# A change to a kernel

A Trainium2 kernel in Tile for eight cores. Each change is traced through the code before it is run; then its result is given, and at the end why.

## The inputs

From the reference program:

~~~python
kernel_name = 'mk_sandwich_d1_jaxref_r8_62fee7'
~~~

The reference program's inputs, by name, type and shape, before any split over the cores:

~~~text
L0_attn_x: bfloat16 [32, 256, 128]
L0_attn_Wq: bfloat16 [128, 1024]
L0_attn_Wk: bfloat16 [128, 1024]
L0_attn_Wv: bfloat16 [128, 1024]
L0_attn_Wo: bfloat16 [1024, 128]
L0_attn_Wf: bfloat16 [128, 16]
L0_attn_bf: bfloat16 [16]
L0_attn_Wg: bfloat16 [128, 1024]
L0_attn_qnw: bfloat16 [1024]
L0_attn_knw: bfloat16 [1024]
L0_attn_onw: bfloat16 [64]
L0_attn_kconv_w: bfloat16 [1024, 4]
L0_attn_vconv_w: bfloat16 [1024, 4]
L0_ffn_n1_w: bfloat16 [128]
L0_ffn_n2_w: bfloat16 [128]
L0_ffn_wq: bfloat16 [128, 128]
L0_ffn_wk: bfloat16 [128, 128]
L0_ffn_wv: bfloat16 [128, 128]
L0_ffn_wo: bfloat16 [128, 128]
L0_ffn_qn_w: bfloat16 [8]
L0_ffn_kn_w: bfloat16 [8]
L0_ffn_gate_w: bfloat16 [4, 128]
L0_ffn_e0_up: bfloat16 [256, 128]
L0_ffn_e0_down: bfloat16 [128, 256]
L0_ffn_e1_w1: bfloat16 [256, 128]
L0_ffn_e1_w2: bfloat16 [256, 128]
L0_ffn_e1_down: bfloat16 [128, 256]
L0_ffn_e2_l1: bfloat16 [256, 128]
L0_ffn_e2_l2: bfloat16 [256, 256]
L0_ffn_e2_l3: bfloat16 [256, 256]
L0_ffn_e2_l4: bfloat16 [128, 256]
L0_ffn_e3_down: bfloat16 [128, 128]
L0_ffn_e3_up: bfloat16 [256, 128]
L0_ffn_e3_out: bfloat16 [128, 256]
~~~

## The kernel

This version passes the check below. Parts that the changes do not touch are left out, as marked.

~~~python
import concourse.tile as tile
import concourse.bass as bass
from concourse import mybir
from concourse.masks import make_identity
BF = mybir.dt.bfloat16
F32 = mybir.dt.float32
F16 = mybir.dt.float16
I32 = mybir.dt.int32
AF = mybir.ActivationFunctionType
OP = mybir.AluOpType
AX = mybir.AxisListType
def input_shard_spec():
    return {"L0_attn_x": (("core_a", "core_b", "hbm"), None, None)}
def kernel(tc, ins, outs):
    nc = tc.nc
    I = {k.replace("L0_", ""): v[(slice(None),) * len(v.shape)] for k, v in ins.items()}
    out_ap = outs[0][:, :, :]
    V, S, G, T = nc.vector, nc.scalar, nc.gpsimd, nc.tensor
    mm = T.matmul
    from contextlib import ExitStack
    es = ExitStack()
    W = es.enter_context(tc.sbuf_pool(name="w", bufs=1))
    P = es.enter_context(tc.sbuf_pool(name="persist", bufs=1))
    R = es.enter_context(tc.sbuf_pool(name="rot", bufs=2))
    PS = es.enter_context(tc.psum_pool(name="ps", bufs=1))
    def pst(dt=F32, shape=(128, 512)):
        return PS.tile(list(shape), dt, name="t1t", tag="t1", bufs=1)
    def pst2(dt=F32, shape=(128, 512)):
        return PS.tile(list(shape), dt, name="t2t", tag="t2", bufs=1)
    def pS():
        return PS.tile([128, 2, 512], F32, name="St", tag="S", bufs=2)
    def po():
        return PS.tile([128, 2, 256], F32, name="oT", tag="oT", bufs=1)
    def pacc(shape=(48, 512)):
        return PS.tile(list(shape), F32, name="acc", tag="acc", bufs=1)
    nosync = mybir.DependencyInfo(mybir.DependencyClass.NoSync, mybir.DependencyReason.DATA)
    table = [None, []]
    def phase(name):
        p = S.preload_act_table_set(name)
        for i in table[1]:
            tc.add_manual_dep(p.ins, i.ins.name, nosync, reason="table order")
        table[0], table[1] = p, []
    def act(out, in_, func, **kw):
        i = S.activation(out, in_, func, **kw)
        if func not in (AF.Square, AF.Copy, AF.Identity) and table[0] is not None:
            tc.add_manual_dep(i.ins, table[0].ins.name, nosync, reason="table order")
            table[1].append(i)
        return i
    uid = [0]
    def nm(s):
        uid[0] += 1
        return f"{s}{uid[0]}"
    def rsqrt(out, v, shape, pool=None):
        pool = pool or R
        n = nm("rs")
        y = pool.tile(shape, F32, name=n + "y", tag="rsy%d" % (shape[-1] * (shape[1] if len(shape) > 2 else 1)))
        t = pool.tile(shape, F32, name=n + "t", tag="rst%d" % (shape[-1] * (shape[1] if len(shape) > 2 else 1)))
        V.tensor_single_scalar(t[:].bitcast(I32), v.bitcast(I32), 1, op=OP.logical_shift_right)
        V.tensor_scalar(y[:].bitcast(I32), t[:].bitcast(I32), -1.0, float(0x5F3759DF), op0=OP.mult, op1=OP.add)
        for it in range(3):
            V.tensor_mul(t[:], y[:], y[:])
            V.scalar_tensor_tensor(t[:], t[:], -0.5, v, op0=OP.mult, op1=OP.mult)
            dst = out if it == 2 else y[:]
            V.scalar_tensor_tensor(dst, t[:], 1.5, y[:], op0=OP.add, op1=OP.mult)
    ident = W.tile([128, 128], BF, name="ident")
# ... lines 66 to 76 left out
    negh = W.tile([128, 128], F32, name="negh")
    G.memset(negh[:], -0.5)
    G.tensor_tensor(trih[:], tri[:], negh[:], op=OP.add)
    epst = W.tile([128, 3], F32, name="epst")
    for i, v in enumerate([1e-5, 1.1920929e-07, 1e-6]):
        G.memset(epst[:, i:i + 1], v)
    s1f = W.tile([128, 16], F32, name="s1f")
    gm = W.tile([128, 3], F32, name="gm")
    V.tensor_reduce(s1f[:], ident[:].rearrange("p (g h) -> p h g", h=16), axis=AX.X, op=OP.add)
    V.tensor_reduce(gm[:, 0:2], ident[:].rearrange("p (a b) -> p a b", b=64)[:, :, 0:32], axis=AX.X, op=OP.add)
    V.tensor_add(gm[:, 0:1], gm[:, 0:1], gm[:, 1:2])
    V.tensor_reduce(gm[:, 1:2], ident[:].rearrange("p (a c h) -> p a c h", c=2, h=16)[:, :, 1, :], axis=AX.XY, op=OP.add)
    V.tensor_scalar_mul(gm[:, 1:2], gm[:, 1:2], -1.0)
    V.tensor_scalar(gm[:, 2:3], gm[:, 0:1], -1.0, None, op0=OP.add)
    s1g = W.tile([128, 16], F32, name="s1g")
    V.tensor_scalar_mul(s1g[:], s1f[:], gm[:, 0:1])
    seld = W.tile([128, 16, 256], F16, name="seld")
    S.copy(seld[:, :, 0:128], s1g[:].unsqueeze(2).to_broadcast([128, 16, 128]))
    S.copy(seld[:, :, 128:256], s1f[:].unsqueeze(2).to_broadcast([128, 16, 128]))
# ... lines 96 to 102 stand in the diff
    G.memset(selA[:], 0.0)
    for m in range(8):
# ... lines 105 to 116 stand in the diff
    V.tensor_copy(bsi[64:128, 1, :], bsr[64:128, :])
    bsz = W.tile([128, 8, 2, 64], BF, name="bsz")
    for a in range(2):
        S.copy(bsz[:, :, a, :], bsi[:, a, :].unsqueeze(2).to_broadcast([128, 8, 64]))
    blk8 = W.tile([128, 16, 8], BF, name="blk8")
    blkt = W.tile([128, 16, 8], BF, name="blkt")
    G.affine_select(blkt[:], ones[:].rearrange("p (a b) -> p a b", b=8), pattern=[[-8, 16], [0, 8]], compare_op=OP.is_ge, fill=0.0, base=0, channel_multiplier=1)
    G.affine_select(blk8[:], blkt[:], pattern=[[8, 16], [0, 8]], compare_op=OP.is_ge, fill=0.0, base=7, channel_multiplier=-1)
    spx = W.tile([128, 2, 8, 2, 4, 16], F32, name="spx", tag="spx")
    G.memset(spx[:], 0.0)
    ld = nc.sync.dma_start
    x_sb = P.tile([128, 8, 128], BF, name="x_sb")
    ld(out=x_sb[:], in_=I["attn_x"].flatten_outer_dims().rearrange("(j p) c -> p j c", p=128))
    wqg = W.tile([128, 2, 1024], BF, name="wqg", tag="wqg")
    wkv = W.tile([128, 2, 1024], BF, name="wkv", tag="wkv")
    wq, wg = wqg[:, 0, :], wqg[:, 1, :]
    wk, wv = wkv[:, 0, :], wkv[:, 1, :]
    wf = W.tile([128, 16], BF, name="wf")
    wo = W.tile([128, 8, 128], BF, name="wo")
    ld(out=wf[:], in_=I["attn_Wf"])
    bfb = W.tile([128, 16], BF, name="bfb")
    ld(out=bfb[:], in_=I["attn_bf"].unsqueeze(0).to_broadcast([128, 16]))
    ld(out=wq, in_=I["attn_Wq"])
    kcb = W.tile([128, 1024, 4], BF, name="kcb", tag="kcb")
    vcb = W.tile([128, 1024, 4], BF, name="vcb", tag="vcb")
    ld(out=wk, in_=I["attn_Wk"])
    ld(out=kcb[:], in_=I["attn_kconv_w"].unsqueeze(0).to_broadcast([128, 1024, 4]))
# ... lines 144 to 153 stand in the diff
    n1c = W.tile([128, 1], BF, name="n1c")
    n2c = W.tile([128, 1], BF, name="n2c")
    ld(out=n1c[:], in_=I["ffn_n1_w"].unsqueeze(1))
    ld(out=n2c[:], in_=I["ffn_n2_w"].unsqueeze(1))
    qk8 = W.tile([128, 2], BF, name="qk8")
    ld(out=qk8[:, 0:1], in_=I["ffn_qn_w"].unsqueeze(0).to_broadcast([16, 8]))
    ld(out=qk8[:, 1:2], in_=I["ffn_kn_w"].unsqueeze(0).to_broadcast([16, 8]))
    ld(out=wo[:], in_=I["attn_Wo"].rearrange("(m p) c -> p m c", p=128))
    nat = W.tile([128, 33, 128], BF, name="nat", tag="nat")
    items = []
    def load_nat(name, ap, rows, cols):
        slots = {}
        nr, ncol = rows // 128, cols // 128
        base = len(items)
# ... lines 168 to 171 left out
        ld(out=nat[:, base:base + nr * ncol, :].rearrange("p (r c) f -> p r (c f)", r=nr),
           in_=ap.rearrange("(r p) f -> p r f", p=128))
        return slots
    sl = {}
# ... lines 176 to 179 left out
        sl[n] = load_nat(n, I["ffn_" + n], r, c)
    nitem = len(items)
    g4 = W.tile([4, 128], BF, name="g4")
    ld(out=g4[:], in_=I["ffn_gate_w"])
    def stats(src_tiles, mv):
        for j, s in enumerate(src_tiles):
            st = R.tile([128, 6], F32, name=nm("bn"), tag="bn", bufs=4)
# ... lines 187 to 198 left out
    xT = P.tile([128, 4, 264], F16, name="xT", tag="xT")
    V.memset(xT[:], 0.0)
    tp = pst(F16, (128, 8, 128))
    for j in range(8):
        T.transpose(tp[:, j, :], xh[:, j, :], id16[:])
    V.tensor_copy(xT[:, :, 8:264], tp[:].rearrange("p (b k) t -> p b (k t)", k=2))
    def xtile(j, sh=0):
        b, k = divmod(j, 2)
        return xT[:, b, 8 + 128 * k - sh:8 + 128 * k - sh + 128]
    gp = pst(F32, (128, 8, 16))
    for j in range(8):
        mm(gp[:, j, :], xtile(j), wf[:], start=True, stop=True)
    z = P.tile([128, 8, 16], F32, name="z")
    V.tensor_tensor(z[:], gp[:], bfb[:].unsqueeze(1).to_broadcast([128, 8, 16]), op=OP.add)
    sp = P.tile([128, 8, 16], F32, name="sp")
    phase("softplus")
    act(sp[:], z[:], AF.Softplus, scale=-1.0)
    phase("silu_and_others")
    wkj = W.tile([128, 4, 1024], F16, name="wkj", tag="wkj")
    wvj = W.tile([128, 4, 1024], F16, name="wvj", tag="wvj")
    for t in range(4):
# ... lines 220 to 240 stand in the diff
            mm(p[:, hf, :], wq[:, 128 * m:128 * m + 128], xT[:, 2 * hf:2 * hf + 2, 8:264], start=True, stop=True)
        S.copy(qraw[:, m, 0:512], p[:, 0, :])
        V.tensor_copy(qraw[:, m, 512:1024], p[:, 1, :])
        sqsum(qraw[:, m, :], 0, m)
    for m in range(8):
        p = pS()
        for hf in range(2):
            for t in range(4):
                mm(p[:, hf, :], wkj[:, t, 128 * m:128 * m + 128], xT[:, 2 * hf:2 * hf + 2, 5 + t:261 + t], start=(t == 0), stop=(t == 3))
# ... lines 250 to 271 stand in the diff
    lb = P.tile([128, 8, 128], F16, name="lb")
    sx = lambda w, j: spx[:, w, j].rearrange("p a g h -> p (a g h)")
    for g2 in range(2):
        U = pst(F32, (128, 4, 128))
        for jj in range(4):
            j = 4 * g2 + jj
            mm(U[:, jj, :], sx(0, j), trih[:], start=True, stop=(j % 2 == 1))
            if j % 2 == 0:
                mm(U[:, jj, :], sx(1, j), negh[:], start=False, stop=False)
                mm(U[:, jj, :], sx(1, j + 1), negh[:], start=False, stop=True)
        lh = R.tile([128, 512], F16, name=nm("lh"), tag="lh", bufs=1)
        Uf = U[:].rearrange("p a b -> p (a b)")
        V.tensor_copy(lh[:], Uf)
        V.scalar_tensor_tensor(lb[:, 4 * g2:4 * g2 + 4, :].rearrange("p a b -> p (a b)"), lh[:], gm[:, 1:2], Uf, op0=OP.mult, op1=OP.add)
    wT = W.tile([128, 33, 128], F16, name="wT")
    for g0 in range(0, nitem, 8):
        n = min(8, nitem - g0)
        tp = pst(BF, (128, 8, 128))
        for i in range(n):
            T.transpose(tp[:, i, :], nat[:, g0 + i, :], ident[:])
# ... lines 292 to 294 left out
    gT = W.tile([128, 4], F16, name="gT")
# ... lines 296 to 304 left out
    for n in ["wo", "e0_down", "e1_down", "e2_l4", "e3_out"]:
        for c in range(1 if n == "wo" else 2):
            V.memset(wT[:, sl[n][(0, c)], 0:32], 0.0)
    onf = W.tile([128, 1], F32, name="onf")
    V.tensor_copy(onf[:], onc[:])
    wo16 = W.tile([128, 8, 128], F16, name="wo16")
    V.tensor_scalar_mul(wo16[:], wo[:], onf[:])
    kmk = W.tile([128, 4], F32, name="kmk")
    V.scalar_tensor_tensor(kmk[:, 0:1], qk8[:, 0:1], float(8 ** -0.5), qk8[:, 1:2], op0=OP.mult, op1=OP.mult)
    hm = W.tile([128, 4, 4, 1], F32, name="hm")
    G.memset(hm[:], 1.0)
    hm2 = W.tile([128, 4, 4], F32, name="hm2")
    G.affine_select(hm2[:], hm[:].rearrange("p a b c -> p a (b c)"), pattern=[[-32, 4], [-8, 4]], compare_op=OP.is_ge, fill=0.0, base=0, channel_multiplier=1)
    hm3 = W.tile([128, 4, 4], F32, name="hm3")
    G.affine_select(hm3[:], hm2[:], pattern=[[32, 4], [8, 4]], compare_op=OP.is_ge, fill=0.0, base=7, channel_multiplier=-1)
    kms = W.tile([128, 4], F32, name="kms")
    V.tensor_reduce(kms[:], hm3[:].rearrange("p a b -> p b a"), axis=AX.X, op=OP.add)
    V.tensor_scalar_mul(kms[:], kms[:], kmk[:, 0:1])
    phase("silu_and_others")
    for j in range(8):
        p = pS()
        for hf in range(2):
# ... lines 327 to 346 stand in the diff
    def arsqrt(out, var, ei, scale=1.0, shape=None):
# ... lines 348 to 353 stand in the diff
        yield
        act(out, t[:], AF.Exp, scale=-0.5)
        yield
    class Bt:
        pass
    B = [Bt() for _ in range(4)]
    def pmask(St):
        for i in range(2):
            mm(St[:, i, 0:384].rearrange("p (k t) -> p k t", t=128)[:, 0:3:2, :], ident[:], mneg[:].unsqueeze(1).to_broadcast([128, 2, 128]),
               start=True, stop=False, skip_group_check=True)
    def two(m):
        return [(i, slice(64 * i, 64 * i + 64)) for i in range(2)]
    def a_qk(b, m):
        j0, j1, t0 = 2 * b, 2 * b + 1, 256 * b
        if m == 0:
            B[b].og = W.tile([128, 8, 256], F32, name=nm("og"), tag=("nat", "spx")[b % 2])
            B[b].PT = {}
        St = pS()
        pmask(St)
        for i, rows in two(m):
            mm(St[:, i, 0:256], kraw[rows, m, t0:t0 + 128], qraw[rows, m, t0:t0 + 256], start=False, stop=False, skip_group_check=True)
        for i, rows in two(m):
            mm(St[:, i, 0:256], lb[rows, j0, :], seld[rows, 2 * m + i, :], start=False, stop=True, skip_group_check=True)
        for i, rows in two(m):
            mm(St[:, i, 256:384], kraw[rows, m, t0 + 128:t0 + 256], qraw[rows, m, t0 + 128:t0 + 256], start=False, stop=False, skip_group_check=True)
        for i, rows in two(m):
            mm(St[:, i, 256:384], lb[rows, j1, :], seld[rows, 2 * m + i, 0:128], start=False, stop=True, skip_group_check=True)
        PT = B[b].PT[m] = R.tile([128, 2, 384], BF, name=nm("PT"), tag="PTa", bufs=4)
        act(PT[:], St[:, :, 0:384], AF.Exp)
    def a_av(b, m):
        j0, j1, t0 = 2 * b, 2 * b + 1, 256 * b
        if m == 0:
            B[b].acc = pacc((128, 512))
        if m % 2 == 0:
            B[b].o = po()
        acc, PT = B[b].acc, B[b].PT[m]
        o = B[b].o[:, m % 2, :]
        for i, rows in two(m):
            mm(o[rows, 0:256], vs[:, j0, 128 * m + 64 * i:128 * m + 64 * i + 64], PT[:, i, 0:256], start=True, stop=False)
        for i, rows in two(m):
            mm(o[rows, 128:256], vs[:, j1, 128 * m + 64 * i:128 * m + 64 * i + 64], PT[:, i, 256:384], start=False, stop=True)
        for i, rows in two(m):
            mm(acc[rows, 256:512], selz[:, m].rearrange("p a b -> p (a b)"), PT[:, i, 0:256], start=(m == 0), stop=False, skip_group_check=True)
        for i, rows in two(m):
            mm(acc[rows, 384:512], selz[:, m].rearrange("p a b -> p (a b)"), PT[:, i, 256:384], start=False, stop=False, skip_group_check=True)
        if m % 2 == 0:
            return
        sq = B[b].sq = R.tile([128, 2, 256], BF, name=nm("osq"), tag="osq")
        act(sq[:], B[b].o[:], AF.Square)
        V.tensor_mul(B[b].og[:, m - 1:m + 1, :], B[b].o[:], gs[:, m - 1:m + 1, t0:t0 + 256])
# ... lines 404 to 410 stand in the diff
        act(z2[:], acc[:, 256:512], AF.Square, scale=1e-3)
        yield
        V.tensor_add(z2[:], z2[:], acc[:, 0:256])
        yield
        rf = R.tile([128, 256], F32, name=nm("rfz"), tag="rfz", bufs=1)
        yield from arsqrt2(rf[:], z2[:], None, 1.0, [128, 256])
        rb = R.tile([128, 256], BF, name=nm("rb"), tag="rb")
# ... lines 418 to 423 stand in the diff
            for i in range(2):
                mm(rp[:, i, :], bsz[:, 2 * c + i].rearrange("p a d -> p (a d)"), rb[:], start=True, stop=True)
            yield
            V.tensor_mul(og2[:, 2 * c:2 * c + 2, :], og[:, 2 * c:2 * c + 2, :], rp[:])
        yield
        ap_ = pst(F32, (128, 2, 128))
        for k in range(2):
            for m in range(8):
                mm(ap_[:, k, :], og2[:, m, 128 * k:128 * k + 128], wo16[:, m, :], start=(m == 0), stop=(m == 7))
        yield
        mv = R.tile([128, 2, 2], F32, name=nm("mv"), tag="mv")
# ... lines 435 to 441 stand in the diff
        yield
        mv2 = R.tile([128, 2, 2], F32, name=nm("mv2"), tag="mv2")
        stats([x1[:, j0 + k, :] for k in range(2)], mv2)
        yield
        va = R.tile([128, 4], F32, name=nm("va"), tag="va")
# ... lines 447 to 459 stand in the diff
        for k in range(2):
            V.tensor_scalar(x2[:, k, :], x1[:, j0 + k, :], mv2[:, k, 0:1], r2[:, k:k + 1], op0=OP.subtract, op1=OP.mult)
        yield
        tp = pst(F16, (128, 2, 128))
        for k in range(2):
            T.transpose(tp[:, k, :], hb[:, k, :], id16[:])
        yield
        hT = R.tile([128, 2, 128], F16, name=nm("hT"), tag="hT")
        V.tensor_copy(hT[:], tp[:])
        yield
        s0 = sl["wq"][(0, 0)]
        p = pst(F32, (128, 2, 256))
        for w in range(2):
            mm(p[:, w, :], wT[:, s0 + w, :], hT[:].rearrange("p a b -> p (a b)"), start=True, stop=True)
        yield
        qk = R.tile([128, 2, 256], F16, name=nm("qk"), tag="qk")
        V.tensor_copy(qk[:], p[:])
        yield
        pv = pst(F32, (128, 2, 128))
        for k in range(2):
            mm(pv[:, k, :], hT[:, k, :], wT[:, s0 + 2, :], start=True, stop=True)
        yield
        V.tensor_copy(v9[:, j0:j0 + 2, :, 0:8], pv[:].rearrange("p k (h d) -> p k h d", d=8))
        sqk = R.tile([128, 512], BF, name=nm("sqk"), tag="kb")
        qkf = qk[:].rearrange("p a b -> p (a b)")
        V.tensor_mul(sqk[:], qkf, qkf)
        yield
# ... lines 487 to 492 stand in the diff
        qT = B[b].qT = R.tile([128, 2, 256], F16, name=nm("qT"), tag="qT")
        V.tensor_mul(qT[:].rearrange("p a b -> p (a b)"), qkf, rk2[:])
        kT = B[b].kT = R.tile([128, 4, 256], F16, name=nm("kT"), tag="sq")
        for jj in range(4):
            V.tensor_scalar_mul(kT[:, jj, :], qT[:, 1, :], kms[:, jj:jj + 1])
    def f_qk(b, u):
        jj, ip = divmod(u, 2)
        qT, kT = B[b].qT, B[b].kT
        if u == 0:
            B[b].PF = {}
        PT = B[b].PF[u] = R.tile([128, 2, 384], BF, name=nm("PTf"), tag="PTf", bufs=3)
        St = pS()
        rr_ = [(i, 32 * (2 * ip + i), slice(32 * (2 * ip + i), 32 * (2 * ip + i) + 32)) for i in range(2)]
        pmask(St)
        for i, r0, rows in rr_:
            mm(St[:, i, 0:256], kT[rows, jj, 0:128], qT[rows, 0, 0:256], start=False, stop=True, skip_group_check=True, tile_position=(r0, 0))
        for i, r0, rows in rr_:
            mm(St[:, i, 256:384], kT[rows, jj, 128:256], qT[rows, 0, 128:256], start=False, stop=True, skip_group_check=True, tile_position=(r0, 0))
        act(PT[:], St[:, :, 0:384], AF.Exp)
    def f_av(b, u):
        jj, ip = divmod(u, 2)
        j0, j1 = 2 * b, 2 * b + 1
        if u == 0:
            B[b].o2 = PS.tile([128, 2, 16, 9], F32, name=nm("o2"), tag="t2", bufs=1)
        o2, PT = B[b].o2, B[b].PF[u]
        for i in range(2):
            h = 4 * (2 * ip + i) + jj
            mm(o2[:, 0, h, :], PT[:, i, 0:128], v9[:, j0, h, :], start=True, stop=True)
            mm(o2[:, 1, h, :], PT[:, i, 128:256], v9[:, j0, h, :], start=True, stop=False)
# ... lines 522 to 528 stand in the diff
        V.tensor_tensor(ao[:], o2[:, :, :, 0:8], rz2[:].unsqueeze(3).to_broadcast([128, 2, 16, 8]), op=OP.mult)
        yield
        tp = pst2(F16, (128, 2, 128))
        for k in range(2):
            T.transpose(tp[:, k, :], ao[:, k].rearrange("p h d -> p (h d)"), id16[:])
        yield
        aoT = R.tile([128, 2, 128], F16, name=nm("aoT"), tag="aoT")
        V.tensor_copy(aoT[:], tp[:])
        yield
        p = pst2(F32, (128, 2, 128))
# ... lines 539 to 545 stand in the diff
        V.tensor_mul(va[:], mv3[:, :, 0], mv3[:, :, 0])
# ... lines 547 to 553 stand in the diff
        yield
        tp = pst2(F16, (128, 2, 128))
        for k in range(2):
            T.transpose(tp[:, k, :], xf[:, k, :], id16[:])
        yield
        V.tensor_copy(xfT[:, j0:j0 + 2, :], tp[:])
    def run(g, n):
        for _ in range(n):
            if g is None:
                return None
            try:
                next(g)
# ... lines 566 to 644 stand in the diff
            for c in range(nin):
                mm(p[:, r, :], wT[:, sl[name][(r, c)], :], src(c, hf), start=(c == 0), stop=(c == nin - 1))
        d = dst[:, 0:nout, 512 * hf:512 * hf + 512]
        if func is None:
            V.scalar_tensor_tensor(d, p[:, 0:nout, :], 0.5, s1[:, 0:nout, 512 * hf:512 * hf + 512], op0=OP.mult, op1=OP.mult)
        elif func == AF.Silu:
            act(d, p[:, 0:nout, :], AF.Tanh, scale=0.5)
            V.scalar_tensor_tensor(d, d, 1.0, p[:, 0:nout, :], op0=OP.add, op1=OP.mult)
        else:
# ... lines 654 to 698 stand in the diff
~~~

## The check

Each version is built for the chip and then run in the instruction-level simulator with its race detector on. The run must end, and the outputs must be finite and agree with the reference within bounds. A version can fail by a data race, a semaphore race, a deadlock, NaN or inf, wrong values, a read of memory that it has not written, or a refusal by the build. The simulator fills memory that was never written with NaN and refuses most reads of bytes that still belong to an earlier tile. Tile gives a tile its slot at its first write; tiles of one tag take their slots in the order in which the code first writes them, while other ready work may be reordered; a deadlock over slots is found when the kernel is built.

## Change 1, to the kernel above

~~~diff
--- before.py
+++ after.py
@@ -96,7 +96,7 @@
     selm = W.tile([128, 8 * 32], BF, name="selm")
     selA = W.tile([128, 8, 2, 8, 8], BF, name="selA")
     selz = W.tile([128, 8, 8, 8], BF, name="selz")
-    V.memset(selm[:], 0.0)
+    G.memset(selm[:], 0.0)
     V.memset(selm[0:64, 0::34], 1.0)
     V.memset(selm[64:128, 1::34], 1.0)
     G.memset(selz[:], 0.0)
@@ -105,12 +105,12 @@
         G.memset(selz[:, m, :, m:m + 1], 1.0)
         G.memset(selA[0:64, m, 0, :, m:m + 1], 1.0 / 64)
         G.memset(selA[64:128, m, 1, :, m:m + 1], 1.0 / 64)
-    one48 = W.tile([48, 64], F16, name="one48")
-    G.memset(one48[:], 1.0)
-    bsel = W.tile([48, 16, 64], F16, name="bsel")
-    G.affine_select(bsel[:], one48[:].unsqueeze(1).to_broadcast([48, 16, 64]), pattern=[[1, 16], [0, 64]], compare_op=OP.is_equal, fill=0.0, base=32, channel_multiplier=-1)
     bsr = W.tile([128, 8], F32, name="bsr")
     V.tensor_reduce(bsr[:], ident[:].rearrange("p (a g m) -> p m a g", g=4, m=8)[:, :, :, 0], axis=AX.X, op=OP.add)
+    s32 = W.tile([128, 16], F32, name="s32")
+    V.tensor_reduce(s32[:], ident[:].rearrange("p (a g h) -> p h a g", g=2, h=16)[:, :, :, 0], axis=AX.X, op=OP.add)
+    wsel = W.tile([128, 64], F16, name="wsel")
+    G.memset(wsel[:], 1.0)
     bsi = W.tile([128, 2, 8], F32, name="bsi")
     V.memset(bsi[:], 0.0)
     V.tensor_copy(bsi[0:64, 0, :], bsr[0:64, :])
@@ -144,10 +144,11 @@
     ld(out=wv, in_=I["attn_Wv"])
     ld(out=wg, in_=I["attn_Wg"])
     ld(out=vcb[:], in_=I["attn_vconv_w"].unsqueeze(0).to_broadcast([128, 1024, 4]))
-    qn16 = W.tile([16, 64], BF, name="qn16")
-    kn16 = W.tile([16, 64], BF, name="kn16")
-    ld(out=qn16[:], in_=I["attn_qnw"].rearrange("(h d) -> h d", d=64))
-    ld(out=kn16[:], in_=I["attn_knw"].rearrange("(h d) -> h d", d=64))
+    qn16 = W.tile([48, 64], BF, name="qn16")
+    kn16 = W.tile([48, 64], BF, name="kn16")
+    for a in range(2):
+        ld(out=qn16[32 * a:32 * a + 16], in_=I["attn_qnw"].rearrange("(h d) -> h d", d=64))
+        ld(out=kn16[32 * a:32 * a + 16], in_=I["attn_knw"].rearrange("(h d) -> h d", d=64))
     onc = W.tile([128, 1], BF, name="onc")
     for i in range(2):
         ld(out=onc[64 * i:64 * i + 64, :], in_=I["attn_onw"].unsqueeze(1))
@@ -220,21 +221,22 @@
         (V if t < 2 else G).tensor_tensor(wkj[:, t, :], wk, kcb[:, :, t], op=OP.mult)
     for t in range(4):
         G.tensor_tensor(wvj[:, t, :], wv, vcb[:, :, t], op=OP.mult)
-    qk16 = W.tile([16, 64], F16, name="qk16")
-    V.scalar_tensor_tensor(qk16[:], qn16[:], 0.125, kn16[:], op0=OP.mult, op1=OP.mult)
-    G.affine_select(bsel[0:16], qk16[:].unsqueeze(1).to_broadcast([16, 16, 64]), pattern=[[1, 16], [0, 64]],
-                    compare_op=OP.is_equal, fill=0.0, base=0, channel_multiplier=-1)
+    for a in range(2):
+        rows = slice(32 * a, 32 * a + 16)
+        V.scalar_tensor_tensor(wsel[rows], qn16[rows], 0.125, kn16[rows], op0=OP.mult, op1=OP.mult)
+    bsel = W.tile([128, 16, 64], F16, name="bsel")
+    G.tensor_tensor(bsel[:], s32[:].unsqueeze(2).to_broadcast([128, 16, 64]), wsel[:].unsqueeze(1).to_broadcast([128, 16, 64]), op=OP.mult)
     qraw = P.tile([128, 8, 1024], F16, name="qraw", tag="big1")
     kraw = P.tile([128, 8, 1024], F16, name="kraw", tag="big2")
     gs = P.tile([128, 8, 1024], F16, name="gs")
     vs = P.tile([128, 8, 1024], F16, name="vs")
-    ss = [PS.tile([48, 512], F32, name="ss0", tag="acc", bufs=1), PS.tile([48, 512], F32, name="ss1", tag="t2", bufs=1)]
+    ssb = pacc((128, 512))
     def sqsum(src, w, m):
         sq = R.tile([128, 1024], BF, name=nm("sq"), tag="sq")
         V.tensor_mul(sq[:], src, src)
-        n = 32 - 16 * w
         for hf in range(2):
-            mm(ss[hf][32 * w:32 * w + n, :], selm[:, 32 * m:32 * m + n], sq[:, 512 * hf:512 * hf + 512], start=(m == 0), stop=(m == 7))
+            g = 32 * (2 * w + hf)
+            mm(ssb[g:g + 32, :], selm[:, 32 * m:32 * m + 32], sq[:, 512 * hf:512 * hf + 512], start=(m == 0), stop=(m == 7))
     for m in range(8):
         p = pS()
         for hf in range(2):
@@ -250,22 +252,24 @@
         act(kraw[:, m, :], p[:].rearrange("p a b -> p (a b)"), AF.Silu)
         sqsum(kraw[:, m, :], 1, m)
     phase("natural_log_exp_and_others")
-    lnr2 = W.tile([48, 2, 1024], F32, name="lnr2", tag="kcb")
-    lnr = lnr2[:, 0, :]
-    r16 = lnr2[:, 1, 0:512].bitcast(F16)
-    for hf in range(2):
-        c = slice(512 * hf, 512 * hf + 512)
-        act(lnr[:, c], ss[hf][:], AF.Ln, bias=epst[0:48, 2:3], scale=1.0 / 64)
-        act(r16[:, c], lnr[:, c], AF.Exp, scale=-0.5)
-    def qknorm(hf, m):
-        c = slice(512 * hf, 512 * hf + 512)
-        pq, pk = pst(), pst2()
-        for w, p in enumerate((pq, pk)):
-            mm(p[:], bsel[32 * w:32 * w + 16, 2 * m:2 * m + 2, :], r16[32 * w:32 * w + 16, c], start=True, stop=True)
-        V.tensor_mul(qraw[:, m, c], qraw[:, m, c], pq[:])
-        kb = R.tile([128, 512], F16, name=nm("kb"), tag="kb")
-        S.copy(kb[:], pk[:])
-        V.tensor_mul(kraw[:, m, c], kraw[:, m, c], kb[:])
+    lnr2 = W.tile([128, 1024], F32, name="lnr2", tag="kcb")
+    r16 = lnr2[:, 512:768].bitcast(F16)
+    act(lnr2[:, 0:512], ssb[:], AF.Ln, bias=epst[:, 2:3], scale=1.0 / 64)
+    act(r16, lnr2[:, 0:512], AF.Exp, scale=-0.5)
+    phase("silu_and_others")
+    def qknorm(m):
+        ps4 = [pst(), pst2(), po(), pacc((128, 512))]
+        for g, p in enumerate(ps4):
+            d = p[:].rearrange("p a b -> p (a b)") if g == 2 else p[:]
+            mm(d, bsel[32 * g:32 * g + 16, 2 * m:2 * m + 2, :], r16[32 * g:32 * g + 16, :], start=True, stop=True, tile_position=(32 * g, 0))
+        for hf in range(2):
+            c = slice(512 * hf, 512 * hf + 512)
+            V.tensor_mul(qraw[:, m, c], qraw[:, m, c], ps4[hf][:])
+        for hf in range(2):
+            c = slice(512 * hf, 512 * hf + 512)
+            kb = R.tile([128, 512], F16, name=nm("kb"), tag="kb")
+            S.copy(kb[:], ps4[2][:].rearrange("p a b -> p (a b)") if hf == 0 else ps4[3][:])
+            V.tensor_mul(kraw[:, m, c], kraw[:, m, c], kb[:])
     for w in range(2):
         for a in range(2):
             V.tensor_copy(spx[:, w, :, a, 2 * w:2 * w + 2, :], sp[:].unsqueeze(2).to_broadcast([128, 8, 2, 16]))
@@ -327,20 +331,18 @@
             for t in range(4):
                 mm(p[:, hf, :], xtile(j, 3 - t), wvj[:, t, 512 * hf:512 * hf + 512], start=(t == 0), stop=(t == 3))
         act(vs[:, j, :], p[:].rearrange("p a b -> p (a b)"), AF.Silu)
-        if j >= 1:
-            qknorm(0, j - 1)
+        if j % 2 == 1:
+            qknorm(j // 2)
     for m in range(8):
         p = pS()
         for hf in range(2):
             mm(p[:, hf, :], wg[:, 128 * m:128 * m + 128], xT[:, 2 * hf:2 * hf + 2, 8:264], start=True, stop=True)
         act(gs[:, m, :], p[:].rearrange("p a b -> p (a b)"), AF.Silu)
-        if m == 0:
-            qknorm(0, 7)
-        qknorm(1, m)
+        if m % 2 == 0:
+            qknorm(4 + m // 2)
     phase("natural_log_exp_and_others")
     x1 = W.tile([128, 8, 128], F32, name="x1", tag="wqg")
     x3 = W.tile([128, 8, 128], F32, name="x3", tag="wkv")
-    x2a = W.tile([128, 8, 128], F32, name="x2a", tag="vcb")
     xfT = P.tile([128, 8, 128], F16, name="xfT")
     v9 = P.tile([128, 8, 16, 9], F16, name="v9")
     V.memset(v9[:, :, :, 8:9], 1.0)
@@ -348,6 +350,8 @@
         t = R.tile(shape, F32, name=nm("ars"), tag="ars%d" % shape[-1], bufs=1 if shape[-1] > 64 else 2)
         act(t[:], var, AF.Ln, bias=epst[0:shape[0], ei:ei + 1] if ei is not None else 0.0, scale=scale)
         act(out, t[:], AF.Exp, scale=-0.5)
+    def psqrt(out, var, eps):
+        G.tensor_scalar(out, var, eps, -0.5, op0=OP.add, op1=OP.pow)
     def arsqrt2(out, var, ei, scale=1.0, shape=None):
         t = R.tile(shape, F32, name=nm("ars"), tag="ars%d" % shape[-1], bufs=1 if shape[-1] > 64 else 2)
         act(t[:], var, AF.Ln, bias=epst[0:shape[0], ei:ei + 1] if ei is not None else 0.0, scale=scale)
@@ -404,7 +408,7 @@
     def a_ss(b, m):
         for i in range(2):
             mm(B[b].acc[:, 0:256], selA[:, m - 1 + i].rearrange("p a g m -> p (a g m)"), B[b].sq[:, i, :], start=False, stop=(m == 7 and i == 1), skip_group_check=True)
-    def a_tail(b):
+    def a_tail1(b):
         j0 = 2 * b
         og, acc = B[b].og, B[b].acc
         z2 = R.tile([128, 256], F32, name=nm("z2"), tag="z2", bufs=1)
@@ -418,6 +422,7 @@
         V.tensor_copy(rb[:], rf[:])
         V.scalar_tensor_tensor(rb[:], rb[:], gm[:, 2:3], rf[:], op0=OP.mult, op1=OP.add)
         yield
+        yield "mid"
         og2 = W.tile([128, 8, 256], F16, name=nm("og2"), tag="wkj")
         for c in range(4):
             rp = pst(F32, (128, 2, 256))
@@ -435,7 +440,8 @@
         stats([ap_[:, k, :] for k in range(2)], mv)
         yield
         ra = R.tile([128, 2], F32, name=nm("ra"), tag="ra")
-        yield from arsqrt2(ra[:], mv[:, :, 1], 0, 1.0, [128, 2])
+        psqrt(ra[:], mv[:, :, 1], 1e-5)
+        yield
         for k in range(2):
             V.tensor_scalar(x1[:, j0 + k, :], ap_[:, k, :], mv[:, k, 0:1], ra[:, k:k + 1], op0=OP.subtract, op1=OP.mult)
         V.tensor_add(x1[:, j0:j0 + 2, :], x1[:, j0:j0 + 2, :], x_sb[:, j0:j0 + 2, :])
@@ -447,13 +453,14 @@
         V.tensor_scalar_add(va[:, 0:2], mv2[:, :, 1], 1e-5)
         V.reciprocal(va[:, 2:4], va[:, 0:2])
         V.tensor_mul(va[:, 2:4], va[:, 2:4], mv2[:, :, 1])
-        V.tensor_scalar_add(va[:, 2:4], va[:, 2:4], 1.1920929e-07)
         yield
         r2 = R.tile([128, 4], F32, name=nm("r2"), tag="r2")
-        yield from arsqrt2(r2[:], va[:], None, 1.0, [128, 4])
+        psqrt(r2[:, 0:2], mv2[:, :, 1], 1e-5)
+        psqrt(r2[:, 2:4], va[:, 2:4], 1.1920929e-07)
+        yield
         rr = R.tile([128, 2], F32, name=nm("rr"), tag="rr")
         V.tensor_mul(rr[:], r2[:, 0:2], r2[:, 2:4])
-        x2 = B[b].x2 = x2a[:, j0:j0 + 2, :]
+        x2 = x3[:, j0:j0 + 2, :]
         hb = R.tile([128, 2, 128], F16, name=nm("hb"), tag="hb")
         for k in range(2):
             V.tensor_scalar(hb[:, k, :], x1[:, j0 + k, :], mv2[:, k, 0:1], rr[:, k:k + 1], op0=OP.subtract, op1=OP.mult)
@@ -487,6 +494,7 @@
         ms = pst()
         mm(ms[:], blk8[:].rearrange("p a b -> p (a b)"), sqk[:], start=True, stop=True)
         yield
+        yield "late"
         rk2 = R.tile([128, 512], F16, name=nm("rk2"), tag="rk2")
         yield from arsqrt2(rk2[:], ms[:], 1, 0.125, [128, 512])
         yield
@@ -522,7 +530,7 @@
             mm(o2[:, 1, h, :], PT[:, i, 256:384], v9[:, j1, h, :], start=False, stop=True)
     def f_tail(b):
         j0 = 2 * b
-        o2, x2 = B[b].o2, B[b].x2
+        o2 = B[b].o2
         ao = R.tile([128, 2, 16, 8], F16, name=nm("ao"), tag="ao")
         rz2 = R.tile([128, 2, 16], F32, name=nm("rz2"), tag="rz2")
         V.reciprocal(rz2[:], o2[:, :, :, 8])
@@ -539,7 +547,7 @@
         for k in range(2):
             mm(p[:, k, :], aoT[:, k, :], wT[:, sl["wo"][(0, 0)], :], start=True, stop=True)
         yield
-        V.tensor_add(x3[:, j0:j0 + 2, :], x2, p[:])
+        V.tensor_add(x3[:, j0:j0 + 2, :], x3[:, j0:j0 + 2, :], p[:])
         mv3 = R.tile([128, 2, 2], F32, name=nm("mv3"), tag="mv3")
         stats([x3[:, j0 + k, :] for k in range(2)], mv3)
         va = R.tile([128, 2], F32, name=nm("va"), tag="vb")
@@ -547,7 +555,8 @@
         V.tensor_add(va[:], va[:], mv3[:, :, 1])
         yield
         r3 = R.tile([128, 2], F32, name=nm("r3"), tag="r3")
-        yield from arsqrt2(r3[:], va[:], 1, 1.0, [128, 2])
+        psqrt(r3[:], va[:], 1.1920929e-07)
+        yield
         xf = R.tile([128, 2, 128], F16, name=nm("xf"), tag="xf")
         for k in range(2):
             V.tensor_scalar_mul(xf[:, k, :], x3[:, j0 + k, :], r3[:, k:k + 1])
@@ -566,79 +575,60 @@
             except StopIteration:
                 return None
         return g
-    if True:
-        for r in range(7):
-            ha, hf_ = r < 4, 0 <= r - 2 < 4
-            t1 = a_tail(r - 1) if 0 <= r - 1 < 4 else None
-            t2 = f_tail(r - 3) if 0 <= r - 3 < 4 else None
-            fq = fv = 0
-            nf = [0, 0, 1, 1, 1, 1, 2, 2] if ha else [1] * 8
-            if not ha and t2 is not None:
-                t2 = run(t2, 99)
-            for k in range(9):
-                if k < 8 and ha:
-                    a_qk(r, k)
-                t2 = run(t2, 3)
-                t1 = run(t1, 2)
-                if hf_ and k < 8:
-                    for _ in range(nf[k]):
-                        f_qk(r - 2, fq)
-                        fq += 1
-                if ha and k >= 1:
-                    a_av(r, k - 1)
-                t1 = run(t1, 2)
-                if hf_ and k >= 2:
-                    t2 = run(t2, 99)
-                    while fv < fq - (1 if k < 8 else 0):
-                        f_av(r - 2, fv)
-                        fv += 1
-                if ha and k >= 2 and k % 2 == 0:
-                    a_ss(r, k - 1)
-            run(t1, 99)
-            run(t2, 99)
-    gl = pst(F32, (128, 8, 4))
-    for j in range(8):
-        mm(gl[:, j, :], xfT[:, j, :], gT[:], start=True, stop=True)
-    lg = P.tile([128, 8, 4], F32, name="lg")
-    V.tensor_scalar(lg[:], gl[:], 3.4028235e38, -3.4028235e38, op0=OP.min, op1=OP.max)
-    mx = P.tile([128, 8], F32, name="mx")
-    V.tensor_reduce(mx[:], lg[:], axis=AX.X, op=OP.max)
-    ex = P.tile([128, 8, 4], F32, name="ex")
-    V.tensor_tensor(ex[:], lg[:], mx[:].unsqueeze(2).to_broadcast([128, 8, 4]), op=OP.subtract)
-    act(ex[:], ex[:], AF.Exp)
-    phase("gelu_and_others")
+    def drain(g):
+        for _ in g:
+            pass
+    def a_units(b, us):
+        for u in us:
+            a_qk(b, u)
+            if u >= 1:
+                a_av(b, u - 1)
+            if u >= 2 and u % 2 == 0:
+                a_ss(b, u - 1)
+            if u == 7:
+                a_av(b, 7)
+                a_ss(b, 7)
+    def f_units(b, us):
+        for u in us:
+            f_qk(b, u)
+            if u >= 1:
+                f_av(b, u - 1)
+            if u == 7:
+                f_av(b, 7)
     lowt = W.tile([128, 4, 4], F32, name="lowt")
     G.affine_select(lowt[:], ones[:, 0:16].rearrange("p (a b) -> p a b", b=4), pattern=[[1, 4], [-1, 4]], compare_op=OP.is_gt, fill=0.0, base=0, channel_multiplier=0)
-    gtm = P.tile([128, 8, 4, 4], F32, name="gtm")
-    eqm = P.tile([128, 8, 4, 4], F32, name="eqm")
-    li = lg[:].unsqueeze(3).to_broadcast([128, 8, 4, 4])
-    lj = lg[:].unsqueeze(2).to_broadcast([128, 8, 4, 4])
-    V.tensor_tensor(gtm[:], lj, li, op=OP.is_gt)
-    V.tensor_tensor(eqm[:], lj, li, op=OP.is_equal)
-    V.tensor_tensor(eqm[:], eqm[:], lowt[:].unsqueeze(1).to_broadcast([128, 8, 4, 4]), op=OP.mult)
-    V.tensor_add(gtm[:], gtm[:], eqm[:])
-    cnt = P.tile([128, 8, 4], F32, name="cnt")
-    V.tensor_reduce(cnt[:], gtm[:], axis=AX.X, op=OP.add)
-    em = P.tile([128, 8, 4], F32, name="em")
-    V.scalar_tensor_tensor(em[:].rearrange("p a b -> p (a b)"), cnt[:].rearrange("p a b -> p (a b)"), 1.5,
-                           ex[:].rearrange("p a b -> p (a b)"), op0=OP.is_lt, op1=OP.mult)
-    sa = P.tile([128, 8], F32, name="sa")
-    sm = P.tile([128, 8], F32, name="sm")
-    V.tensor_reduce(sa[:], ex[:], axis=AX.X, op=OP.add)
-    V.tensor_reduce(sm[:], em[:], axis=AX.X, op=OP.add)
-    V.scalar_tensor_tensor(sm[:], sa[:], 1e-8, sm[:], op0=OP.mult, op1=OP.add)
-    V.reciprocal(sm[:], sm[:])
     wts = P.tile([128, 8, 4], F32, name="wts")
-    V.tensor_tensor(wts[:], em[:], sm[:].unsqueeze(2).to_broadcast([128, 8, 4]), op=OP.mult)
-    hbig = P.tile([128, 8, 1024], F16, name="hbig", tag="big2")
-    h0 = hbig[:, 0:2, :]
-    h1 = hbig[:, 2:4, :]
-    h2a = hbig[:, 4:6, :]
-    h2b = hbig[:, 6:8, :]
-    h3a = P.tile([128, 1, 1024], F16, name="h3a", tag="xT")
-    h3s1 = W.tile([128, 4, 1024], F16, name="h3s1", tag="vcb")
-    h3 = h3s1[:, 0:2, :]
-    s1 = h3s1[:, 2:4, :]
+    def gate(hf):
+        gl = pst2(F32, (128, 4, 4))
+        for j in range(4):
+            mm(gl[:, j, :], xfT[:, 4 * hf + j, :], gT[:], start=True, stop=True)
+        lg = R.tile([128, 4, 4], F32, name=nm("lg"), tag="g_lg")
+        V.tensor_scalar(lg[:], gl[:], 3.4028235e38, -3.4028235e38, op0=OP.min, op1=OP.max)
+        mx = R.tile([128, 4], F32, name=nm("mx"), tag="g_mx")
+        V.tensor_reduce(mx[:], lg[:], axis=AX.X, op=OP.max)
+        ex = R.tile([128, 4, 4], F32, name=nm("ex"), tag="g_ex")
+        V.tensor_tensor(ex[:], lg[:], mx[:].unsqueeze(2).to_broadcast([128, 4, 4]), op=OP.subtract)
+        act(ex[:], ex[:], AF.Exp)
+        gtm = R.tile([128, 4, 4, 4], F32, name=nm("gtm"), tag="g_gtm")
+        eqm = R.tile([128, 4, 4, 4], F32, name=nm("eqm"), tag="g_eqm")
+        li = lg[:].unsqueeze(3).to_broadcast([128, 4, 4, 4])
+        lj = lg[:].unsqueeze(2).to_broadcast([128, 4, 4, 4])
+        V.tensor_tensor(gtm[:], lj, li, op=OP.is_gt)
+        V.tensor_tensor(eqm[:], lj, li, op=OP.is_equal)
+        V.tensor_tensor(eqm[:], eqm[:], lowt[:].unsqueeze(1).to_broadcast([128, 4, 4, 4]), op=OP.mult)
+        V.tensor_add(gtm[:], gtm[:], eqm[:])
+        cnt = R.tile([128, 4, 4], F32, name=nm("cnt"), tag="g_cnt")
+        V.tensor_reduce(cnt[:], gtm[:], axis=AX.X, op=OP.add)
+        em = R.tile([128, 4, 4], F32, name=nm("em"), tag="g_em")
+        V.scalar_tensor_tensor(em[:].rearrange("p a b -> p (a b)"), cnt[:].rearrange("p a b -> p (a b)"), 1.5,
+                               ex[:].rearrange("p a b -> p (a b)"), op0=OP.is_lt, op1=OP.mult)
+        sa = R.tile([128, 4], F32, name=nm("sa"), tag="g_sa")
+        sm = R.tile([128, 4], F32, name=nm("sm"), tag="g_sm")
+        V.tensor_reduce(sa[:], ex[:], axis=AX.X, op=OP.add)
+        V.tensor_reduce(sm[:], em[:], axis=AX.X, op=OP.add)
+        V.scalar_tensor_tensor(sm[:], sa[:], 1e-8, sm[:], op0=OP.mult, op1=OP.add)
+        V.reciprocal(sm[:], sm[:])
+        V.tensor_tensor(wts[:, 4 * hf:4 * hf + 4, :], em[:], sm[:].unsqueeze(2).to_broadcast([128, 4, 4]), op=OP.mult)
     def layer(dst, name, src, nin, nout, func, hf):
         p = pS()
         for r in range(nout):
@@ -654,45 +644,93 @@
             act(d, p[:, 0:nout, :], func)
     fx = lambda c, hf: xfT[:, 4 * hf:4 * hf + 4, :]
     fh = lambda t: (lambda c, hf: t[:, c, 512 * hf:512 * hf + 512])
-    for hf in range(2):
-        layer(s1, "e1_w1", fx, 1, 2, AF.Silu, hf)
-        layer(h1, "e1_w2", fx, 1, 2, None, hf)
     fin = P.tile([128, 8, 128], BF, name="fin", tag="xh")
     out_r = out_ap.flatten_outer_dims().rearrange("(r j p) c -> p r j c", p=128, j=8)
-    every = P.tile([128, 4, 8, 256], BF, name="every", tag="big1")
-    for hf in range(2):
+    def moe(hf, tags):
         layer(h2a, "e2_l1", fx, 1, 2, AF.Gelu, hf)
+        layer(s1, "e1_w1", fx, 1, 2, AF.Silu, hf)
+        layer(h2b, "e2_l2", fh(h2a), 2, 2, AF.Gelu, hf)
         layer(h3a, "e3_down", fx, 1, 1, AF.Gelu, hf)
+        layer(h1, "e1_w2", fx, 1, 2, None, hf)
+        layer(h2a, "e2_l3", fh(h2b), 2, 2, AF.Gelu, hf)
+        layer(h3, "e3_up", fh(h3a), 1, 2, AF.Gelu, hf)
         layer(h0, "e0_up", fx, 1, 2, AF.Gelu, hf)
-        layer(h2b, "e2_l2", fh(h2a), 2, 2, AF.Gelu, hf)
-        layer(h3, "e3_up", fh(h3a), 1, 2, AF.Gelu, hf)
-        layer(h2a, "e2_l3", fh(h2b), 2, 2, AF.Gelu, hf)
-        mv = R.tile([128, 4, 2], F32, name=nm("mvf"), tag="mvf")
-        for jj in range(4):
-            j = 4 * hf + jj
-            p = (pst, pst2)[jj % 2](F32, (128, 4, 128))
-            for e, (n, hsrc) in enumerate([("e0_down", h0), ("e1_down", h1), ("e2_l4", h2a), ("e3_out", h3)]):
-                for c in range(2):
-                    mm(p[:, e, :], hsrc[:, c, 128 * j:128 * j + 128], wT[:, sl[n][(0, c)], :], start=(c == 0), stop=(c == 1))
-            for e in range(4):
-                V.scalar_tensor_tensor(x3[:, j, :], p[:, e, :], wts[:, j, e:e + 1], x3[:, j, :], op0=OP.mult, op1=OP.add)
-            st = R.tile([128, 6], F32, name=nm("bn"), tag="bn", bufs=4)
-            V.bn_stats(st[:], x3[:, j, :])
-            V.bn_aggr(mv[:, jj, :], st[:])
-        va = R.tile([128, 4], F32, name=nm("vaf"), tag="vaf")
-        rf = R.tile([128, 4], F32, name=nm("rf"), tag="rf")
-        V.tensor_scalar_add(va[:], mv[:, :, 1], 1e-5)
-        rsqrt(rf[:], va[:], [128, 4])
-        for jj in range(4):
-            j = 4 * hf + jj
-            V.tensor_scalar(x3[:, j, :], x3[:, j, :], mv[:, jj, 0:1], rf[:, jj:jj + 1], op0=OP.subtract, op1=OP.mult)
-            V.tensor_add(fin[:, j, :], x3[:, j, :], x1[:, j, :])
         for bb in range(2):
             b = 2 * hf + bb
-            with tc.collective(replica_groups=[list(range(8))], shared_outs=[every[:, b]], sems=1) as cc:
-                (recv,) = cc.sems
-                cc.remote_dma_broadcast_einops(every[:, b], fin[:, 2 * b:2 * b + 2, :].rearrange("p j c -> p (j c)"), remote_sem=recv, repeat="R p f -> S p R f")
-                cc.wait_inc(recv, 16, acquire=[every[:, b]])
+            mv = R.tile([128, 2, 2], F32, name=nm("mvf"), tag="mvf")
             for k in range(2):
-                nc.sync.dma_start(out=out_r[:, :, 2 * b + k, :], in_=every[:, b, :, 128 * k:128 * k + 128])
+                j = 2 * b + k
+                p = tags[k]()
+                for e, (n, hsrc) in [(1, ("e1_down", h1)), (2, ("e2_l4", h2a)), (3, ("e3_out", h3)), (0, ("e0_down", h0))]:
+                    for c in range(2):
+                        mm(p[:, e, :], hsrc[:, c, 128 * j:128 * j + 128], wT[:, sl[n][(0, c)], :], start=(c == 0), stop=(c == 1))
+                for e in (1, 2, 3, 0):
+                    V.scalar_tensor_tensor(x3[:, j, :], p[:, e, :], wts[:, j, e:e + 1], x3[:, j, :], op0=OP.mult, op1=OP.add)
+                st = R.tile([128, 6], F32, name=nm("bn"), tag="bn", bufs=4)
+                V.bn_stats(st[:], x3[:, j, :])
+                V.bn_aggr(mv[:, k, :], st[:])
+            rf = R.tile([128, 2], F32, name=nm("rf"), tag="rf")
+            psqrt(rf[:], mv[:, :, 1], 1e-5)
+            for k in range(2):
+                j = 2 * b + k
+                V.tensor_scalar(x3[:, j, :], x3[:, j, :], mv[:, k, 0:1], rf[:, k:k + 1], op0=OP.subtract, op1=OP.mult)
+            V.tensor_add(fin[:, 2 * b:2 * b + 2, :], x3[:, 2 * b:2 * b + 2, :], x1[:, 2 * b:2 * b + 2, :])
+    def exchange(b):
+        with tc.collective(replica_groups=[list(range(8))], shared_outs=[every[:, b]], sems=1) as cc:
+            (recv,) = cc.sems
+            cc.remote_dma_broadcast_einops(every[:, b], fin[:, 2 * b:2 * b + 2, :].rearrange("p j c -> p (j c)"), remote_sem=recv, repeat="R p f -> S p R f")
+            cc.wait_inc(recv, 16, acquire=[every[:, b]])
+        for k in range(2):
+            nc.sync.dma_start(out=out_r[:, :, 2 * b + k, :], in_=every[:, b, :, 128 * k:128 * k + 128])
+    dn = lambda f: (lambda: f(F32, (128, 4, 128)))
+    accd = lambda: PS.tile([128, 4, 128], F32, name="accd", tag="acc", bufs=1)
+    od = lambda: PS.tile([128, 4, 128], F32, name="od", tag="oT", bufs=1)
+    a_units(0, range(8))
+    drain(a_tail1(0))
+    a_units(1, range(8))
+    drain(a_tail1(1))
+    for u in range(4):
+        a_units(2, [u])
+        f_units(0, [2 * u, 2 * u + 1])
+    drain(f_tail(0))
+    a_units(2, range(4, 8))
+    drain(a_tail1(2))
+    for u in range(4):
+        a_units(3, [u])
+        f_units(1, [2 * u, 2 * u + 1])
+    drain(f_tail(1))
+    a_units(3, range(4, 8))
+    t = a_tail1(3)
+    for x in t:
+        if x == "mid":
+            break
+    gate(0)
+    f_units(2, range(8))
+    phase("gelu_and_others")
+    for x in t:
+        if x == "late":
+            break
+    hbig = P.tile([128, 8, 1024], F16, name="hbig", tag="big2")
+    h0 = hbig[:, 0:2, :]
+    h1 = hbig[:, 2:4, :]
+    h2a = hbig[:, 4:6, :]
+    h2b = hbig[:, 6:8, :]
+    h3a = P.tile([128, 1, 1024], F16, name="h3a", tag="xT")
+    h3s1 = W.tile([128, 4, 1024], F16, name="h3s1", tag="vcb")
+    h3 = h3s1[:, 0:2, :]
+    s1 = h3s1[:, 2:4, :]
+    every = P.tile([128, 4, 8, 256], BF, name="every", tag="big1")
+    moe(0, [accd, od])
+    phase("natural_log_exp_and_others")
+    drain(t)
+    drain(f_tail(2))
+    exchange(0)
+    exchange(1)
+    f_units(3, range(8))
+    drain(f_tail(3))
+    gate(1)
+    phase("gelu_and_others")
+    moe(1, [dn(pst), dn(pst2)])
+    exchange(2)
+    exchange(3)
     es.close()
~~~

### Trace

1. The hunks in order.
- `selm` memset moves to GpSimd.
- `one48` and the old `bsel` go; `s32` and `wsel` [128,64] come.
- `qn16`/`kn16` grow to 48 rows, loaded at 0 and 32.
- `bsel` becomes [128,16,64]; `ss` becomes one bank `ssb` (tag acc), one quadrant per (w, hf).
- `lnr2` [128,1024] (tag kcb); `qknorm(m)` covers four products on t1, t2, oT, acc; an extra `phase` is added.
- The `qknorm` call sites change and `x2a` goes.
- `psqrt` (GpSimd pow) replaces several `arsqrt2`.
- `a_tail` becomes `a_tail1` with "mid" and "late" yields; x2 lives in `x3`.
- The schedule, gate, MoE and exchange are rewritten.

2. Does `selm` feed the new quadrants correctly? `selm[0:64, 0::34]` sets element 34m, which is column 2m of block m; `1::34` sets 2m+1. Columns 16..31 of each block stay zero. `mm(ssb[g:g + 32, :], selm[:, 32 * m:32 * m + 32], ...)` therefore writes all 32 rows, with 16 zero rows. g is 0, 32 for q and 64, 96 for k. Ln of 0/64 + 1e-6 is finite, and exp(-0.5 ln 1e-6) is 1000, inside fp16. All 128 rows of `ssb` are written before the Ln reads them.

3. Do four accumulation groups in one bank destroy each other's bits? Each has `start=(m == 0)`. The Trainium skill's PSUM page says the clear covers the bank only on the quadrants written, and each group owns one quadrant. q's groups finish before k's start. The TensorE page lists 96 as a column start for an output. No `tile_position` is given at g = 96; the printed lines do not show how the builder infers it, so a small doubt about the build remains.

4. Is `bsel` right? `s32` reduces ident over a with g = 0, so s32[p,h] is 1 where p mod 32 equals h < 16. `wsel` is filled with 1.0, then rows 0:16 and 32:48 get 0.125·qn·kn from loaded rows only; rows 16:32 of `qn16` are never read. Quadrants 0 and 1 carry q weights, 2 and 3 carry 1.0, as the old rows 0 and 32 did. `G.tensor_tensor` reads and writes SBUF only.

5. Is `r16` in bounds and unaliased? `lnr2[:, 512:768].bitcast(F16)` is 512 halves; the Ln output occupies 0:512. The total is 4096 B in the kcb slot of 8192 B. kcb's readers, the `wkj` products, precede it.

6. `qknorm` by hand, m = 0: g = 0..3 go to t1, t2, oT, acc, one bank each (oT is 2·256 fp32). `tile_position=(32 * g, 0)` matches the operand rows 0, 32, 64, 96. Outputs lie in different banks, so row tiles never meet in one. g0, g1 multiply qraw halves 0, 1; g2, g3 go through `kb` to kraw halves. Calls: j = 1,3,5,7 give m 0..3; m = 0,2,4,6 give 4..7. All eight are normalised once. acc's first tile `ssb` is last read by Ln, which `r16` needs anyway.

7. Does the extra `phase("silu_and_others")` break the table order? No `act` in the printed lines follows before the second silu phase, so the second preload gets no edge from `table[1]`. It could be ordered loosely against Ln and Exp. The ScalarE page says a back-end pass places a load before every activation that needs one, which leaves this a cost rather than a value. Data edges are unaffected.

8. `psqrt`: operands are `mv`, `mv2`, `va`, `r2`, `ra`, `r3`, `rf`, all SBUF, legal for GpSimd. (var + eps)^-0.5 equals the old expression. `r2[:, 0:2]` takes mv2's variance with 1e-5, and `r2[:, 2:4]` takes va with 1.19e-7 after that add was removed from va; no epsilon is doubled or lost. All four columns are written before `rr` reads them.

9. `x2 = x3[:, j0:j0+2, :]` is written in `a_tail1(b)`, read and overwritten in `f_tail(b)`, then accumulated in `moe`. Every block b runs those three in that order. No other writer of those columns intervenes.

10. Does `a_units` keep the old attention order? u = 0: qk0. u = 2: qk2, av1 (sets sq), ss1. u = 7: qk7, av6, av7, ss7. Split calls ([0],[1],...) carry state through B[b]. acc's start at m = 0 precedes ss1's first unflagged write, which therefore overwrites. PTa holds at most two live tiles against four; PTf holds two against three.

11. Slot deadlock around the suspended generator? At "mid", `acc` of block 3 has had both reads (Square and add), so acc is free. gate(0) takes t2 after f_tail(1), then o2 of block 2 takes t2 and holds it through moe(0). At "late", `ms` holds t1. moe(0) uses S, acc and oT through `accd`, `od`, never t1 or t2. Then `drain(t)` reads `ms`, f_tail(2) reads o2 before its `pst2`, and moe(1) uses t1 and t2 after both are free. Nothing waits in a ring. `sqk` in kb and `qk` survive meanwhile, since moe uses neither tag.

12. Early slot reuse: hbig (big2) and every (big1) are first written after the last kraw/qraw readers in a_qk(3,7); h3a replaces xT, h3s1 replaces vcb; og2 on wkj follows the k convolution. Peers' writes into `every` are under `tc.collective` with `shared_outs`, whose ready signals hold peers.

13. Gate and MoE: gate(0) reads xfT 0..3, written by f_tail(0), f_tail(1); gate(1) reads 4..7 after f_tail(3). In moe, l1→h2a, l2→h2b, l3→h2a, s1→h1, h3a→h3, so each source precedes its use. Expert indices 1,2,3,0 match `wts[:, j, e]`. Names such as `h2a` and `every` are bound before `moe(0)` and `exchange(0)` run. Between "mid" and "late" no printed line issues a table activation, so the gelu phase holds.

14. Space: additions are a few hundred bytes, and x2a shared a slot, so no sum is needed.

15. No fault is established. The riskiest new access is the t1/t2 hold across moe(0), closed by `moe(0, [accd, od])`; the residual risks are the output at partition 96 and GpSimd pow at build. The forecast is a pass.

Verdict before the run: it passes the check (chance of passing: 75 in 100).

### Result

The version was refused by the build.

~~~text
AssertionError: tensor_scalar on nc.gpsimd: op0=add and op1=pow must each be one of bypass, add, subtract, mult, max, min, is_equal, is_gt, is_ge, is_le, is_lt, the Pool engine's TENSOR_SCALAR op set (neuron-cc: NCC_IXCG966 "Instruction engine check failed (Pool)"; a bit-vector op pair is a Vector-engine-only form there, NCC_IBIR766). not_equal and the bit-vector ops run on nc.vector.tensor_scalar; divide, pow, mod and abs_max on neither engine's tensor_scalar
~~~

## Trying a fix

The message refuses `tensor_scalar` on `nc.gpsimd` because `op1=pow` is outside the Pool engine's op set, and adds that pow runs on neither engine's `tensor_scalar`. The change's new helper issues exactly that: `G.tensor_scalar(out, var, eps, -0.5, op0=OP.add, op1=OP.pow)`. Its first call in execution order is `psqrt(ra[:], mv[:, :, 1], 1e-5)` in `a_tail1(0)`. Step 8 called the helper legal; step 15 left it as a residual risk. Replacing `G` by `V` would be refused too. A repair that adds no table switches to the gelu phase has to supply (var + eps)^-0.5 without an activation table, because `moe(0, [accd, od])` calls it under gelu. The kernel's `rsqrt` does this with Vector shifts, multiplies and adds. All five `psqrt` calls cover two columns, so one body with shape [128, 2] mends all of them. No other printed line uses pow.

~~~diff
--- before.py
+++ after.py
@@ -352,5 +352,7 @@
         act(out, t[:], AF.Exp, scale=-0.5)
     def psqrt(out, var, eps):
-        G.tensor_scalar(out, var, eps, -0.5, op0=OP.add, op1=OP.pow)
+        pv = R.tile([128, 2], F32, name=nm("pv"), tag="pv")
+        V.tensor_scalar_add(pv[:], var, eps)
+        rsqrt(out, pv[:], [128, 2])
     def arsqrt2(out, var, ei, scale=1.0, shape=None):
         t = R.tile(shape, F32, name=nm("ars"), tag="ars%d" % shape[-1], bufs=1 if shape[-1] > 64 else 2)
~~~

The helper now uses only Vector forms that the version before the change already built. Three Newton steps keep the error well below the bounds. The tags `pv`, `rsy2` and `rst2` add little space, and no tile of them outlives its call. The build stopped in `a_tail1(0)`, so the rewritten schedule, the suspended tail and the exchanges have not yet been tried; a second fault there is the main risk. Chance of passing: 77 in 100.

The patched version passed the check.

The run confirms that the build accepts the patched version and that its outputs agree with the reference; it was not run on a chip. The patch cures the fault for the check: `pow` is gone, and Vector shifts, multiplies and adds compute the value. The calls of `psqrt` still need no activation table. It gives up the placement on GpSimd: twelve Vector instructions replace one per call, though `arsqrt2` stays available in the tails outside the gelu phase.

## Why change 1 failed

The rule is that both operations of a Pool `tensor_scalar` must belong to that instruction's permitted set. It comes from the message; operand memory, shapes and values do not enter into it. Before the change the printed lines formed the inverse square root by `rsqrt` on Vector or by Ln and Exp activations, as in `r16`, `arsqrt` and `arsqrt2`, and no printed Pool instruction raised to a power.

On a chip. The build refuses this version, so no program exists and nothing reaches a chip.

The trace in hindsight. Step 8 went wrong: "all SBUF, legal for GpSimd". It checked the memory space of the operands, then the formula and the epsilons, and took the operation pair as legal for the instruction without testing it. Step 15 named "GpSimd pow at build" as a residual risk but had followed nothing behind it, and ranked it below a pass.

The printed code gave a warning, not proof. `OP.pow` was a new operation in the printed lines, on an engine that had not computed the inverse square root there, and the diff prints it in full. The permitted set itself became visible only in the message.

The deciding points of steps 9 and 13, on `x3` and on the order of the experts, hold. They do not bear on this refusal.

To carry over. When a change moves arithmetic to GpSimd's `tensor_scalar`, check `op0` and `op1` each against that instruction's permitted set, apart from operand memory and the formula; `pow` is outside it on GpSimd and on Vector alike.
